# A change to a kernel

A Trainium2 kernel in Tile for eight cores. Each change is traced through the code before it is run; then its result is given, and at the end why.

## The inputs

From the reference program:

~~~python
kernel_name = 'mk_decoder_postln_d1_seqx_r8_cc8c5e'
~~~

The reference program's inputs, by name, type and shape, before any split over the cores:

~~~text
x: bfloat16 [32, 64, 256]
ctx_2048: bfloat16 [32, 64, 256]
L0_attn_w_project: bfloat16 [768, 256]
L0_attn_w_out: bfloat16 [256, 256]
L0_xattn_Wq: bfloat16 [64, 64]
L0_xattn_bq: bfloat16 [64]
L0_xattn_Wk: bfloat16 [64, 64]
L0_xattn_bk: bfloat16 [64]
L0_xattn_Wv: bfloat16 [64, 64]
L0_xattn_bv: bfloat16 [64]
L0_xattn_Wo: bfloat16 [64, 64]
L0_xattn_bo: bfloat16 [64]
L0_ffn_w1: bfloat16 [1024, 256]
L0_ffn_b1: bfloat16 [1024]
L0_ffn_ln_g: bfloat16 [1024]
L0_ffn_ln_b: bfloat16 [1024]
L0_ffn_w2: bfloat16 [256, 1024]
L0_ffn_b2: bfloat16 [256]
~~~

## The kernel

This version passes the check below.

~~~python
import math
import numpy as np
import ml_dtypes
import concourse.bass as bass
import concourse.tile as tile
from concourse import mybir
F32 = mybir.dt.float32
BF = mybir.dt.bfloat16
F16 = mybir.dt.float16
ACT = mybir.ActivationFunctionType
ALU = mybir.AluOpType
AX = mybir.AxisListType
EPS = 1e-5
MAGIC = 1536.0
WMAGIC = 192.0
SH = ("core_a", "core_b", "hbm")
def input_shard_spec():
    return {"x": (SH, None, None), "ctx_2048": (SH, None, None)}
def _consts():
    a = np.zeros((128, 192), np.float32)
    a[:, 0:128] = np.eye(128)
    k = np.arange(128) % 64
    a[:, 128:192] = np.where(k[:, None] > np.arange(64)[None, :], -1e9, 0.0)
    c = np.zeros((128, 512), np.float32)
    kc = 8
    inv = 1.0 / 10000.0 ** (np.arange(0, kc, 2, dtype=np.float32) / kc)
    f = np.arange(256, dtype=np.float32)[:, None] * inv[None, :].astype(np.float32)
    pos = np.concatenate([f, f], axis=-1)
    cos, sin = np.cos(pos).T, np.sin(pos).T
    c[:, 0:256] = np.tile(np.concatenate([cos, sin, cos, sin]), (4, 1))
    c[:, 256:512] = np.tile(np.concatenate([cos, cos, sin, sin]), (4, 1))
    R = np.zeros((8, 8), np.float32)
    for i in range(4):
        R[i, i + 4] = -1.0
        R[i + 4, i] = 1.0
    I8 = np.eye(8, dtype=np.float32)
    e = np.zeros((64, 640), np.float32)
    for h in range(8):
        for blk, (mq, mk) in enumerate([(I8, I8), (R, I8), (I8, R), (R, R)]):
            e[8 * h:8 * h + 8, 32 * h + 8 * blk:32 * h + 8 * blk + 8] = mq.T
            e[8 * h:8 * h + 8, 256 + 32 * h + 8 * blk:256 + 32 * h + 8 * blk + 8] = mk.T
    e[:, 512:576] = np.eye(64)
    e[:, 576:640] = np.eye(64)
    return [v.astype(ml_dtypes.bfloat16) for v in (a, c, e)]
def _constf():
    c = np.zeros((128, 4), np.float32)
    par = (np.arange(128) // 16) % 2
    c[:, 0] = par == 0
    c[:, 1] = par == 1
    c[:, 2] = -0.5
    return c
FLOOR = 1e-5 * math.sqrt(EPS)
def kernel(tc, ins, outs):
    nc = tc.nc
    out = outs[0][:, :, :]
    ins = {k: v[tuple(slice(None) for _ in v.shape)] for k, v in ins.items()}
    V, S, G, PE = nc.vector, nc.scalar, nc.gpsimd, nc.tensor
    ca, cc_, ce = _consts()
    ca_d = nc.inline_tensor(ca, name="kconst_a")
    cc_d = nc.inline_tensor(cc_, name="kconst_c")
    ce_d = nc.inline_tensor(ce, name="kconst_e")
    cf_d = nc.inline_tensor(_constf(), name="kconst_f")
    with tc.sbuf_pool(name="wp", bufs=1) as wp, \
         tc.sbuf_pool(name="work", bufs=2) as wk:
        def sb(name, shape, dt=BF):
            return wp.tile(shape, dt, name=name)
        ring = [0]
        def psS(dt=F32, n=1024, k=None):
            if k is None:
                k = ring[0] % 3
                ring[0] += 1
            return pools[0].tile([128, n], dt, name="psS%d" % k, tag="S%d" % k, bufs=1)
        def psm(shape, dt=F32, tag="M"):
            return pools[0].tile(shape, dt, name="ps" + tag, tag=tag, bufs=1)
        pools = [None]
        xs = sb("xs", [128, 2, 256])
        wpj = sb("wpj", [128, 6, 256])
        wou = sb("wou", [128, 2, 256])
        ca = sb("ca", [128, 192])
        ct = sb("ct", [128, 512])
        ce = sb("ce", [64, 640])
        cf = sb("cf", [128, 4], F32)
        cx = sb("cx", [128, 2, 256])
        wq = sb("wq", [64, 4, 64])
        bi = sb("bi", [64, 4])
        w1 = sb("w1", [128, 8, 256])
        w2 = sb("w2", [128, 2, 1024])
        b1z = sb("b1z", [128, 1024])
        lg = sb("lg", [128, 1024])
        lb = sb("lb", [128, 1024])
        b2 = sb("b2", [128, 256])
        SP = nc.sync
        wpv = ins["L0_attn_w_project"].rearrange("(c p) d -> p c d", p=128)
        SP.dma_start(out=ca[:], in_=ca_d[:, :])
        S.dma_start(out=wpj[:, 0:4], in_=wpv[:, 0:4])
        SP.dma_start(out=xs[:], in_=ins["x"].flatten_outer_dims().rearrange("(p q) d -> q p d", q=128))
        S.dma_start(out=wpj[:, 4:6], in_=wpv[:, 4:6])
        nc.scalar.preload_act_table_set("natural_log_exp_and_others")
        SP.dma_start(out=cf[:], in_=cf_d[:, :])
        SP.dma_start(out=ce[:], in_=ce_d[:, :])
        SP.dma_start(out=wou[:], in_=ins["L0_attn_w_out"].rearrange("(c p) d -> p c d", p=128))
        SP.dma_start(out=cx[:], in_=ins["ctx_2048"].flatten_outer_dims().rearrange("(p q) d -> q p d", q=128))
        SP.dma_start(out=ct[:], in_=cc_d[:, :])
        SP.dma_start(out=w1[:], in_=ins["L0_ffn_w1"].rearrange("(c p) d -> p c d", p=128))
        SP.dma_start(out=w2[:], in_=ins["L0_ffn_w2"].rearrange("(c p) d -> p c d", p=128))
        for i, n in ((1, "Wk"), (0, "Wq"), (2, "Wv"), (3, "Wo")):
            G.dma_start(out=wq[:, i, :], in_=ins["L0_xattn_" + n])
        with nc.allow_non_contiguous_dma(reason="bias columns"):
            for i, n in ((1, "bk"), (0, "bq"), (2, "bv"), (3, "bo")):
                G.dma_start(out=bi[:, i:i + 1], in_=ins["L0_xattn_" + n].unsqueeze(1))
        ident, maskn = ca[:, 0:128], ca[:, 128:192]
        trq, trk = ct[:, 0:256], ct[:, 256:512]
        eqk = [ce[:, 0:256], ce[:, 256:512]]
        dup64 = ce[:, 512:640]
        mh = cf[:, 2:3]
        vab = sb("vab", [128, 2, 2, 16, 17])
        wxT = sb("wxT", [128, 2, 2, 256])
        wbd = sb("wbd", [128, 2, 128])
        dz = [sb("dz%d" % p, [128, 128]) for p in range(2)]
        v9 = [sb("v9_%d" % p, [128, 2, 2, 8, 9]) for p in range(2)]
        onesf = sb("onesf", [128, 128], F32)
        wrm = sb("wrm", [128, 512])
        V.memset(wrm[:], 0.0)
        V.memset(vab[:], 0.0)
        for p in range(2):
            V.memset(vab[0:64, p, 0, :, 16:17], 1.0)
            V.memset(vab[64:128, p, 1, :, 16:17], 1.0)
        V.memset(wxT[:], 0.0)
        V.memset(wbd[:], 0.0)
        for p in range(2):
            G.memset(v9[p][:, :, :, :, 8:9], 1.0)
        G.memset(b1z[:].bitcast(F32), 0.0)
        G.memset(onesf[:], 1.0)
        for p in range(2):
            G.memset(dz[p][:], 0.0)
        SP.dma_start(out=b1z[0:1, :], in_=ins["L0_ffn_b1"].unsqueeze(0))
        SP.dma_start(out=lg[:], in_=ins["L0_ffn_ln_g"].partition_broadcast(128))
        SP.dma_start(out=lb[:], in_=ins["L0_ffn_ln_b"].partition_broadcast(128))
        SP.dma_start(out=b2[:], in_=ins["L0_ffn_b2"].partition_broadcast(128))
        xT = [sb("xT%d" % p, [128, 2, 128]) for p in range(2)]
        wpT = sb("wpT", [128, 2, 768])
        woT = sb("woT", [128, 2, 256])
        qT = [[sb("qT%d%d" % (p, e), [128, 2, 128]) for e in range(2)] for p in range(2)]
        kT = [sb("kT%d" % p, [128, 2, 128]) for p in range(2)]
        PT = [sb("PT%d" % p, [128, 4, 4, 64]) for p in range(2)]
        rc = sb("rc", [128, 96], F32)
        rcs = rc[:, 0:32].rearrange("p (a h o) -> p a h o", a=2, o=1)
        rcx = rc[:, 32:96].rearrange("p (a b t h o) -> p a b t h o", a=2, b=2, t=2, o=1)
        x1 = [sb("x1_%d" % p, [128, 256]) for p in range(2)]
        sts = {}
        def masks(p):
            sts[p] = [psm([128, 256], tag="B%d" % j) for j in range(4)]
            for j in range(4):
                PE.matmul(sts[p][j][:].rearrange("k (a q) -> k a q", a=4), ident,
                          maskn.unsqueeze(1).to_broadcast([128, 4, 64]), start=True, stop=False, skip_group_check=True)
        def trans4(dst, src):
            for dh in range(2):
                for c in range(2):
                    PE.transpose(dst[:, dh, c * 128:(c + 1) * 128], src[:, c, dh * 128:(dh + 1) * 128], ident)
        def x_trans(p, dst):
            for dh in range(2):
                PE.transpose(dst[:, dh, :], xs[:, p, dh * 128:(dh + 1) * 128], ident)
            V.tensor_copy(xT[p][:], dst)
        def proj(p, o_, b0):
            for c in range(2):
                for dh in range(2):
                    PE.matmul(o_[:, c, :], wpT[:, dh, b0 + c * 128:b0 + (c + 1) * 128], xT[p][:, dh, :], start=dh == 0, stop=dh == 1)
        def proj_v(p, o_):
            for dh in range(2):
                PE.matmul(o_, xT[p][:, dh, :], wpT[:, dh, 512:768], start=dh == 0, stop=dh == 1)
            cp = V.tensor_copy if p == 0 else S.copy
            cp(vab[0:64, p, 0, :, 0:16], o_[0:64].rearrange("q (h c) -> q h c", c=16))
            cp(vab[64:128, p, 1, :, 0:16], o_[64:128].rearrange("q (h c) -> q h c", c=16))
        def scores(p):
            for c in range(2):
                for par in range(2):
                    for bb in range(2):
                        for j in range(4):
                            o = (c * 2 + par) * 64
                            PE.matmul(sts[p][j][64 * bb:64 * bb + 64, o:o + 64],
                                      kT[p][32 * j:32 * j + 32, c, 64 * bb:64 * bb + 64],
                                      qT[p][par][32 * j:32 * j + 32, c, 64 * bb:64 * bb + 64],
                                      start=False, stop=True, skip_group_check=True)
            for j in range(4):
                S.activation(PT[p][:, j].rearrange("k a q -> k (a q)"), sts[p][j][:], ACT.Exp, scale=0.25)
        def layernorm(o, s, nm):
            st6 = wk.tile([128, 6], F32, name=nm + "_st")
            mv = wk.tile([128, 2], F32, name=nm + "_mv")
            ve = wk.tile([128, 1], F32, name=nm + "_ve")
            rs = wk.tile([128, 1], F32, name=nm + "_rs")
            V.bn_stats(st6[:], s)
            V.bn_aggr(mv[:], st6[:])
            V.tensor_scalar(ve[:], mv[:, 1:2], EPS, None, ALU.add)
            G.tensor_tensor(rs[:], ve[:], mh, ALU.pow)
            yield
            V.tensor_scalar(o, s, mv[:, 0:1], rs[:], ALU.subtract, ALU.mult)
            return mv, rs
        def self_tail(p, tags="MMM"):
            o = psm([128, 16, 17], tag=tags[0])
            for h in range(16):
                c, j, par = h // 8, (h % 8) // 2, h % 2
                for bb in range(2):
                    PE.matmul(o[64 * bb:64 * bb + 64, h], PT[p][:, j, c * 2 + par, :], vab[:, p, bb, h], start=True, stop=True)
            yield
            att = wk.tile([128, 16, 16], BF, name="att")
            V.reciprocal(rcs[:, p], o[:, :, 16:17])
            V.tensor_tensor(att[:], o[:, :, 0:16], rcs[:, p].to_broadcast([128, 16, 16]), ALU.mult)
            yield
            af = att[:].rearrange("q h c -> q (h c)")
            t = psm([128, 2, 128], BF, tag=tags[1])
            for dh in range(2):
                PE.transpose(t[:, dh, :], af[:, dh * 128:(dh + 1) * 128], ident)
            aT = wk.tile([128, 2, 128], BF, name="aT")
            V.tensor_copy(aT[:], t[:])
            yield
            t = psm([128, 256], tag=tags[2])
            for dh in range(2):
                PE.matmul(t[:], aT[:, dh, :], woT[:, dh, :], start=dh == 0, stop=dh == 1)
            s1 = wk.tile([128, 256], F32, name="s1")
            V.tensor_tensor(s1[:], t[:], xs[:, p, :], ALU.add)
            yield from layernorm(x1[p][:], s1[:], "ln1")
        bx = sb("bx", [128, 5], F32)
        bvd = sb("bvd", [128, 1])
        KS = [[sb("KS%d%d" % (p, g), [128, 2, 256]) for g in range(2)] for p in range(2)]
        QS = [[sb("QS%d%d" % (p, g), [128, 2, 256]) for g in range(2)] for p in range(2)]
        def cross_wx(i, t):
            for half in range(2):
                PE.matmul(t[64 * half:64 * half + 64, :], wq[:, i, :], eqk[i], start=True, stop=True)
            S.copy(wxT[0:64, i, 0, :], t[0:64, :])
            S.copy(wxT[64:128, i, 1, :], t[64:128, :])
        def cross_wbd(t):
            for i in range(2):
                for half in range(2):
                    PE.matmul(t[64 * half:64 * half + 64, i, :], wq[:, 2 + i, :], ident[0:64, 0:64], start=True, stop=True)
            S.copy(wbd[0:64, :, 0:64], t[0:64])
            S.copy(wbd[64:128, :, 64:128], t[64:128])
        def cross_bias(t):
            for i in range(2):
                for g in range(2):
                    PE.matmul(t[:, 2 * i + g:2 * i + g + 1], eqk[i][:, g * 128:(g + 1) * 128], bi[:, i:i + 1], start=True, stop=True)
            PE.matmul(t[:, 4:5], dup64, bi[:, 2:3], start=True, stop=True)
            S.copy(bx[:, 0:4], t[:, 0:4])
            S.copy(bvd[:], t[:, 4:5])
        def cross_bias_o(t):
            PE.matmul(t[:], wbd[:, 1, :], bvd[:], start=True, stop=False)
            PE.matmul(t[:], dup64, bi[:, 3:4], start=False, stop=True)
            V.tensor_copy(bx[:, 4:5], t[:])
        def rope_mm(t, i, g, src):
            for bb in range(2):
                PE.matmul(t[:, bb, :], wxT[:, i, bb, g * 128:(g + 1) * 128], src, start=True, stop=True)
        def ks_stt(p, g, t):
            V.scalar_tensor_tensor(KS[p][g][:], t, bx[:, 2 + g:3 + g], trk.unsqueeze(1).to_broadcast([128, 2, 256]), ALU.add, ALU.mult)
        def ks_evac(p, g, t):
            kb = wk.tile([128, 2, 256], BF, name="kb")
            S.activation(kb[:], t, ACT.Identity, bias=bx[:, 2 + g:3 + g])
            G.tensor_tensor(KS[p][g][:], kb[:], trk.unsqueeze(1).to_broadcast([128, 2, 256]), ALU.mult)
        def qs_evac(p, g, t, bbs=(0, 1)):
            for bb in bbs:
                V.scalar_tensor_tensor(QS[p][g][:, bb, :], t[:, bb, :], bx[:, g:g + 1], trq, ALU.add, ALU.mult)
        def v_mm(p, t):
            for sc in range(2):
                PE.matmul(t[:, sc].rearrange("p b c -> p (b c)"), cx[:, p, sc * 128:(sc + 1) * 128], wbd[:, 0, :], start=True, stop=True)
        def v_evac(p, t):
            V.tensor_copy(v9[p][:, :, :, :, 0:8].rearrange("s k b h c -> s (k b) h c"), t[:].rearrange("s k b (h c) -> s (k b) h c", c=8))
        isq = 1.0 / math.sqrt(8.0)
        on = [sb("on%d" % p, [128, 256]) for p in range(2)]
        ont = [sb("ont%d" % p, [128, 2, 2, 8, 8]) for p in range(2)]
        x2 = [sb("x2_%d" % p, [128, 256]) for p in range(2)]
        accs = {}
        sct, pts = {}, {}
        def unit(u):
            return u // 8, u // 4 % 2, 2 * (u % 2), u // 2 % 2
        def scores_x(b):
            for u in (2 * b, 2 * b + 1):
                sct[u] = psS().rearrange("s (j c t) -> s j c t", j=2, c=2)
            p, bb, _, g = unit(2 * b)
            for sc in range(2):
                for j in range(4):
                    PE.matmul(sct[2 * b + j // 2][:, j % 2, sc, :], KS[p][g][32 * j:32 * j + 32, bb, sc * 128:(sc + 1) * 128],
                              QS[p][g][32 * j:32 * j + 32, bb, :], start=True, stop=True)
        def exp_x(u):
            pts[u] = wk.tile([128, 2, 2, 256], BF, name="pt", bufs=8)
            S.activation(pts[u][:], sct[u][:], ACT.Exp, scale=isq)
        def pv_heads(p, bb, h, pt):
            for tb in range(2):
                for sc in range(2):
                    PE.matmul(accs[p, bb][:, tb, h, :], pt[:, sc, tb * 128:(tb + 1) * 128], v9[p][:, sc, bb, h, :], start=sc == 0, stop=sc == 1)
        def norm_x(p, bb):
            acc = accs[p, bb]
            V.reciprocal(rcx[:, p, bb], acc[:, :, :, 8:9])
            V.tensor_tensor(ont[p][:, :, bb], acc[:, :, :, 0:8], rcx[:, p, bb].to_broadcast([128, 2, 8, 8]), ALU.mult)
        def pv_x(u):
            p, bb, j0, g = unit(u)
            if u % 4 == 0:
                accs[p, bb] = psm([128, 2, 8, 9], tag="A")
            for jj in range(2):
                pv_heads(p, bb, 4 * g + j0 + jj, pts[u][:, jj])
            if u % 4 == 3:
                norm_x(p, bb)
        lnst = {}
        def cross_tail(p):
            t = psm([128, 256], BF)
            for tb in range(2):
                PE.transpose(t[:, tb * 128:(tb + 1) * 128], ont[p][:, tb].rearrange("t b h c -> t (b h c)"), ident)
            V.tensor_copy(on[p][:], t[:])
            yield
            t = psm([128, 256])
            PE.matmul(t[:], wbd[:, 1, :], on[p][:], start=True, stop=True)
            s2 = wk.tile([128, 256], F32, name="s2")
            V.scalar_tensor_tensor(s2[:], t[:], bx[:, 4:5], x1[p][:], ALU.add, ALU.add)
            lnst[p] = yield from layernorm(x2[p][:], s2[:], "ln2")
        onesb = sb("onesb", [128, 1])
        G.memset(onesb[:], 1.0)
        wa = [sb("wa%d" % i, [128, 2048]) for i in range(2)]
        mw = sb("mw", [128, 2], F32)
        iw = sb("iw", [128, 2], F32)
        w1T = sb("w1T", [128, 2, 1024])
        w2T = sb("w2T", [128, 8, 256])
        identh = sb("identh", [128, 128], F16)
        wfl = [w1[:].rearrange("p c d -> p (c d)"), w2[:].rearrange("p c d -> p (c d)")]
        wz = [sb("wz%d" % i, [128, 2048]) for i in range(2)]
        def w_abs(i, k, eng):
            ks, U16 = slice(k * 1024, (k + 1) * 1024), mybir.dt.uint16
            eng.tensor_scalar(wa[i][:, ks].bitcast(U16), wfl[i][:, ks].bitcast(U16), 0x7FFF, None, ALU.bitwise_and)
        def w_scale(i, tag):
            t = psm([128, 1], tag=tag)
            for c in range(16):
                PE.matmul(t[:], wa[i][:, c * 128:(c + 1) * 128], onesb[:], start=c == 0, stop=c == 15)
            wt = wk.tile([128, 1], F32, name="wt")
            V.tensor_copy(wt[:], t[:])
            yield
            t = psm([128, 1], tag=tag)
            PE.matmul(t[:], onesf[:], wt[:], start=True, stop=True)
            V.tensor_scalar(mw[:, i:i + 1], t[:], 1.0 / 262144.0, 1e-5, ALU.mult, ALU.max)
            V.reciprocal(iw[:, i:i + 1], mw[:, i:i + 1])
        wcs = {}
        def w_q1(i, k):
            ks = slice(k * 1024, (k + 1) * 1024)
            wcs[i, k] = wk.tile([128, 1024], BF, name="wc", bufs=4)
            G.tensor_scalar(wcs[i, k][:], wfl[i][:, ks], iw[:, i:i + 1], WMAGIC, ALU.mult, ALU.add)
        def w_q2(i, k):
            ks = slice(k * 1024, (k + 1) * 1024)
            V.tensor_scalar(wz[i][:, ks], wcs[i, k][:], WMAGIC - 1.0, WMAGIC + 1.0, ALU.max, ALU.min)
        def w_trans(i, q, t):
            for c in range(8):
                if i == 0:
                    src = wz[0][:, c * 256 + q * 128:c * 256 + q * 128 + 128]
                else:
                    ic, dd = q * 4 + c // 2, c % 2
                    src = wz[1][:, dd * 1024 + ic * 128:dd * 1024 + ic * 128 + 128]
                PE.transpose(t[:, c * 128:(c + 1) * 128], src, ident)
        def w_evac(i, q, t):
            dst = w1T[:, q, :] if i == 0 else w2T[:, q * 4:(q + 1) * 4, :].rearrange("p c d -> p (c d)")
            V.tensor_scalar(dst, t, WMAGIC, None, ALU.subtract)
        def w1_trans(q):
            t = psm([128, 1024], BF)
            w_trans(0, q, t)
            w_evac(0, q, t[:])
        every = [sb("every0", [128, 8, 258]), sb("every1", [128, 8, 256])]
        mine = [sb("mine0", [128, 258]), sb("mine1", [128, 256])]
        def col(nm):
            return wk.tile([128, 1], F32, name=nm)
        hs = [slice(0, 512), slice(512, 1024)]
        fst = [{}, {}]
        def ffn_quant(p):
            F = fst[p]
            mv, rs = lnst[p]
            ms, rr, am, tq, qs, a, dq, hdq, idq = [col("f%d" % i) for i in range(9)]
            V.tensor_reduce(am[:], x2[p][:], AX.X, ALU.max, apply_absolute_value=True)
            V.tensor_scalar(tq[:], am[:], FLOOR, 1.0 / 127.0, ALU.max, ALU.mult)
            V.reciprocal(qs[:], tq[:])
            xq = wk.tile([128, 256], F16, name="xq")
            V.scalar_tensor_tensor(ms[:], rs[:], mv[:, 1:2], rs[:], ALU.mult, ALU.mult)
            V.tensor_scalar(xq[:], x2[p][:], qs[:], MAGIC, ALU.mult, ALU.add)
            V.tensor_scalar(ms[:], ms[:], EPS, None, ALU.add)
            G.tensor_tensor(rr[:], ms[:], mh, ALU.pow)
            yield
            t = psm([128, 2, 128], F16)
            for dh in range(2):
                PE.transpose(t[:, dh, :], xq[:, dh * 128:(dh + 1) * 128], identh[:])
            xqT = wk.tile([128, 2, 128], BF, name="xqT")
            V.tensor_scalar(xqT[:], t[:], MAGIC, 127.0, ALU.subtract, ALU.min)
            F["xqT"] = xqT
            yield
            V.tensor_scalar(a[:], am[:], rr[:], 1e-5, ALU.mult, ALU.max)
            V.tensor_scalar(dq[:], a[:], mw[:, 0:1], 1.0 / 127.0, ALU.mult, ALU.mult)
            V.reciprocal(idq[:], dq[:])
            V.tensor_scalar(hdq[:], dq[:], 0.5, None, ALU.mult)
            V.tensor_copy(dz[p][:, 0:1], idq[:])
            t = psm([128, 128], BF)
            PE.transpose(t[:], dz[p][:], ident)
            dzT = wk.tile([128, 128], BF, name="dzT")
            yield
            V.tensor_copy(dzT[:], t[:])
            F.update(dzT=dzT, hdq=hdq)
        def ffn_u(p):
            fst[p]["u"] = psS(k=1 + p)
        def warm_on(t, n):
            for _ in range(n):
                PE.matmul(t, wrm[:, 0:128], wrm[:, 0:t.shape[-1]], start=True, stop=True)
        def ffn_mm1a(p, hh=(0, 1)):
            F = fst[p]
            for h in [hs[i] for i in hh]:
                for dh in range(2):
                    PE.matmul(F["u"][:, h], F["xqT"][:, dh, :], w1T[:, dh, h], start=dh == 0, stop=False)
        def ffn_mm1b(p):
            F = fst[p]
            for h in hs:
                PE.matmul(F["u"][:, h], F["dzT"][:], b1z[:, h], start=False, stop=True)
        def ffn_act(p):
            F = fst[p]
            u, hdq = F["u"], F["hdq"]
            th = wk.tile([128, 1024], F32, name="th")
            sl = wk.tile([128, 1024], F32, name="sl")
            ge = wk.tile([128, 1024], BF, name="ge")
            st = wk.tile([128, 2, 6], F32, name="fst")
            for h in hs:
                S.activation(th[:, h], u[:, h], ACT.Tanh, scale=hdq[:])
            for h in hs:
                yield
                V.scalar_tensor_tensor(sl[:, h], th[:, h], 1.0, u[:, h], ALU.add, ALU.mult)
                S.activation(ge[:, h], sl[:, h], ACT.Gelu, scale=hdq[:])
            for i, h in enumerate(hs):
                yield
                V.bn_stats(st[:, i, :], ge[:, h])
            mv2 = wk.tile([128, 2], F32, name="fmv")
            V.bn_aggr(mv2[:], st[:].rearrange("p a b -> p (a b)"))
            ve, r2, ssq, am2, tq2, qs2, rr2, a2, dq2 = [col("g%d" % i) for i in range(9)]
            V.tensor_scalar(ve[:], mv2[:, 1:2], EPS, None, ALU.add)
            G.tensor_tensor(r2[:], ve[:], mh, ALU.pow)
            x2b = wk.tile([128, 256], BF, name="x2b")
            G.tensor_tensor(x2b[:], x2[p][:], b2[:], ALU.add)
            yield
            z = wk.tile([128, 1024], BF, name="z")
            y = wk.tile([128, 1024], BF, name="y")
            if p == 0:
                nb = col("nb")
                V.tensor_scalar(nb[:], mv2[:, 0:1], r2[:], -1.0, ALU.mult, ALU.mult)
                S.activation(z[:], ge[:], ACT.Identity, scale=r2[:], bias=nb[:])
                yield
                V.tensor_tensor(z[:], z[:], lg[:], ALU.mult)
                V.tensor_tensor(y[:], z[:], lb[:], ALU.add)
            else:
                V.scalar_tensor_tensor(z[:], ge[:], mv2[:, 0:1], lg[:], ALU.subtract, ALU.mult)
                yield
                V.scalar_tensor_tensor(y[:], z[:], r2[:], lb[:], ALU.mult, ALU.add)
            sq = wk.tile([128, 1024], BF, name="sq")
            S.activation(sq[:], y[:], ACT.Square, accum_out=ssq[:])
            yield
            V.tensor_reduce(am2[:], y[:], AX.X, ALU.max, apply_absolute_value=True)
            V.tensor_scalar(tq2[:], am2[:], FLOOR, 1.0 / 127.0, ALU.max, ALU.mult)
            V.reciprocal(qs2[:], tq2[:])
            yq = wk.tile([128, 1024], F16, name="yq")
            yqT = wk.tile([128, 1024], BF, name="yqT")
            o = psm([128, 256], tag="A")
            warm_on(o[:], 10 * p)
            ts = [psS(F16, 512, k=0), psm([128, 512], F16)]
            for i, h in enumerate(hs):
                V.tensor_scalar(yq[:, h], y[:, h], qs2[:], MAGIC, ALU.mult, ALU.add)
                for c in range(4):
                    cc = slice(i * 512 + c * 128, i * 512 + (c + 1) * 128)
                    PE.transpose(ts[i][:, c * 128:(c + 1) * 128], yq[:, cc], identh[:])
            V.tensor_scalar(ssq[:], ssq[:], 1.0 / 1024.0, EPS, ALU.mult, ALU.add)
            G.tensor_tensor(rr2[:], ssq[:], mh, ALU.pow)
            yield
            for i, h in enumerate(hs):
                V.tensor_scalar(yqT[:, h], ts[i][:], MAGIC, 127.0, ALU.subtract, ALU.min)
                for c in range(4 * i, 4 * i + 4):
                    PE.matmul(o[:], yqT[:, c * 128:(c + 1) * 128], w2T[:, c, :], start=c == 0, stop=c == 7)
            V.tensor_scalar(a2[:], am2[:], rr2[:], 1e-5, ALU.mult, ALU.max)
            V.tensor_scalar(dq2[:], a2[:], mw[:, 1:2], 1.0 / 127.0, ALU.mult, ALU.mult)
            yield
            s3 = wk.tile([128, 256], F32, name="s3")
            V.scalar_tensor_tensor(s3[:], o[:], dq2[:], x2b[:], ALU.mult, ALU.add)
            yield from layernorm(mine[p][:, 0:256], s3[:], "ln3")
        def exchange(p):
            with tc.collective(replica_groups=[list(range(8))], shared_outs=[every[p][:]], sems=1) as cc:
                (recv,) = cc.sems
                inc = cc.remote_dma_broadcast_einops(every[p][:], mine[p][:], remote_sem=recv, repeat="R p f -> S p R f")
                cc.wait_inc(recv, inc, acquire=[every[p][:]])
            nc.sync.dma_start(out=out.flatten_outer_dims().rearrange("(r p q) d -> p q r d", r=8, p=2)[p], in_=every[p][:, :, 0:256])
        cnt = sb("cnt", [128, 2], F32)
        okc = sb("okc", [128, 2], F32)
        unsafe = sb("unsafe", [128, 1], mybir.dt.int32)
        def check_ranges():
            cj = wk.tile([128, 96], BF, name="cj")
            V.tensor_scalar(cj[:], rc[:], 1e25, 0.0, ALU.is_le, ALU.add, accum_out=cnt[:, 0:1])
            V.tensor_scalar(cj[:], rc[:], 1e-25, 0.0, ALU.is_ge, ALU.add, accum_out=cnt[:, 1:2])
            V.tensor_reduce(okc[:, 0:1], cnt[:], AX.X, ALU.add)
            V.tensor_scalar(mine[0][:, 256:258], okc[:, 0:1].to_broadcast([128, 2]), 191.5, None, ALU.is_ge)
        def gather_flag():
            V.tensor_reduce(okc[:, 1:2], every[0][:, :, 256], AX.X, ALU.add)
            t = psm([128, 1], tag="S2")
            PE.matmul(t[:], onesf[:], okc[:, 1:2], start=True, stop=True)
            V.tensor_scalar(unsafe[:], t[:], 1023.5, None, ALU.is_lt)
        def recompute():
            nm = sb("nm", [128, 4, 32])
            V.memset(nm[:], 0.0)
            def sel(j, i, n):
                return ident[32 * j:32 * j + 32, 32 * j + i:32 * j + i + 1].to_broadcast([32, n])
            def neg_max_T():
                t = psm([128, 128], BF, "M")
                PE.transpose(t[:], nm[:].rearrange("p j i -> p (j i)"), ident)
                nmT = wk.tile([128, 128], BF, name="nmT")
                V.tensor_copy(nmT[:], t[:])
                return nmT
            for p in range(2):
                for j in range(4):
                    t = psm([128, 4, 64], tag="S%d" % (j % 3))
                    for a_ in range(4):
                        for bb in range(2):
                            o = t[64 * bb:64 * bb + 64, a_, :]
                            PE.matmul(o, maskn, ident[:, 0:64], start=True, stop=False, skip_group_check=True)
                            PE.matmul(o, qT[p][a_ % 2][32 * j:32 * j + 32, a_ // 2, 64 * bb:64 * bb + 64],
                                      kT[p][32 * j:32 * j + 32, a_ // 2, 64 * bb:64 * bb + 64], start=False, stop=True, skip_group_check=True)
                    V.tensor_reduce(nm[:, j, 0:4], t[:], AX.X, ALU.max, negate=True)
                nmT = neg_max_T()
                for j in range(4):
                    t = psm([128, 256], tag="S%d" % (j % 3))
                    PE.matmul(t[:].rearrange("k (a q) -> k a q", a=4), ident,
                              maskn.unsqueeze(1).to_broadcast([128, 4, 64]), start=True, stop=False, skip_group_check=True)
                    for a_ in range(4):
                        for bb in range(2):
                            o = t[64 * bb:64 * bb + 64, 64 * a_:64 * a_ + 64]
                            PE.matmul(o, kT[p][32 * j:32 * j + 32, a_ // 2, 64 * bb:64 * bb + 64],
                                      qT[p][a_ % 2][32 * j:32 * j + 32, a_ // 2, 64 * bb:64 * bb + 64], start=False, stop=False, skip_group_check=True)
                            PE.matmul(o, sel(j, a_, 64), nmT[32 * j:32 * j + 32, 64 * bb:64 * bb + 64], start=False, stop=True, skip_group_check=True)
                    S.activation(PT[p][:, j].rearrange("k a q -> k (a q)"), t[:], ACT.Exp, scale=0.25)
                run(self_tail(p))
                for g in range(2):
                    qa = psm([128, 2, 256])
                    rope_mm(qa, 0, g, x1[p][:])
                    qs_evac(p, g, qa)
                for bb in range(2):
                    for h in range(8):
                        g, j = h // 4, h % 4
                        t = psm([128, 2, 256], tag="S%d" % (h % 3))
                        for c in range(2):
                            PE.matmul(t[:, c, :], QS[p][g][32 * j:32 * j + 32, bb, c * 128:(c + 1) * 128], KS[p][g][32 * j:32 * j + 32, bb, :],
                                      start=True, stop=True)
                        V.tensor_reduce(nm[:, j, 2 * g:2 * g + 2], t[:], AX.X, ALU.max, negate=True)
                    nmT = neg_max_T()
                    accs[p, bb] = psm([128, 2, 8, 9], tag="A")
                    for h in range(8):
                        g, j = h // 4, h % 4
                        t = psm([128, 2, 256], tag="S%d" % (h % 3))
                        for sc in range(2):
                            PE.matmul(t[:, sc, :], KS[p][g][32 * j:32 * j + 32, bb, sc * 128:(sc + 1) * 128],
                                      QS[p][g][32 * j:32 * j + 32, bb, :], start=True, stop=False, skip_group_check=True)
                            for c in range(2):
                                PE.matmul(t[:, sc, c * 128:(c + 1) * 128], sel(j, 2 * g + c, 128), nmT[32 * j:32 * j + 32, :], start=False, stop=True, skip_group_check=True)
                        pt = wk.tile([128, 2, 256], BF, name="ptf")
                        S.activation(pt[:], t[:], ACT.Exp, scale=isq)
                        pv_heads(p, bb, h, pt)
                    norm_x(p, bb)
                run(cross_tail(p))
                run(ffn_quant(p))
                ffn_u(p)
                ffn_mm1a(p)
                ffn_mm1b(p)
                run(ffn_act(p))
            for p in range(2):
                exchange(p)
        def run(gen, n=99):
            for _ in range(n):
                if next(gen, "end") == "end":
                    return
        E = mybir.EngineType
        def warm(n, cols=512, tag="B0"):
            wt_ = psm([128, 512], tag=tag)
            for _ in range(n):
                PE.matmul(wt_[:, 0:cols], wrm[:, 0:128], wrm[:, 0:cols], start=True, stop=True)
        with tc.manual_schedule(engines={E.PE, E.Activation, E.DVE, E.Pool}):
          with tc.psum_pool(name="ps1", bufs=1) as ps1:
            pools[0] = ps1
            T2 = [128, 2, 256]
            warm(5)
            masks(0)
            mt = psm([128, 2, 128], BF, "B4")
            x_trans(0, mt[:])
            tq_ = psm(T2, BF, "B5")
            trans4(tq_, wpj[:, 0:2])
            S.copy(wpT[:, :, 0:256], tq_[:])
            tk_ = psm(T2, BF, "B6")
            trans4(tk_, wpj[:, 2:4])
            V.tensor_copy(wpT[:, :, 256:512], tk_[:])
            q0 = psm([128, 2, 128], tag="B4")
            proj(0, q0, 0)
            S.activation(qT[0][0][:], q0[:], ACT.Copy, scale=cf[:, 0:1])
            tv_ = psm(T2, BF, "B7")
            trans4(tv_, wpj[:, 4:6])
            k0 = psm([128, 2, 128], tag="B5")
            proj(0, k0, 256)
            V.tensor_copy(kT[0][:], k0[:])
            V.tensor_scalar(qT[0][1][:], q0[:], cf[:, 1:2], None, ALU.mult)
            S.copy(wpT[:, :, 512:768], tv_[:])
            xt1 = psm([128, 2, 128], BF, "B6")
            x_trans(1, xt1[:])
            scores(0)
            v0 = psm([128, 256], tag="B7")
            proj_v(0, v0[:])
            q1 = psm([128, 2, 128], tag="B4")
            proj(1, q1, 0)
            k1 = psm([128, 2, 128], tag="B5")
            proj(1, k1, 256)
            V.tensor_scalar(qT[1][1][:], q1[:], cf[:, 1:2], None, ALU.mult)
            to_ = psm(T2, BF, "B6")
            trans4(to_, wou)
            st0 = self_tail(0, ("B7", "B4", "B5"))
            run(st0, 1)
            S.activation(qT[1][0][:], q1[:], ACT.Copy, scale=cf[:, 0:1])
            S.copy(woT[:], to_)
            run(st0, 1)
            V.tensor_copy(kT[1][:], k1[:])
            wx = psm([128, 256], tag="B0")
            cross_wx(1, wx[:])
            wx = psm([128, 256], tag="B1")
            cross_wx(0, wx[:])
            bt = psm([128, 2, 64], tag="B2")
            cross_wbd(bt)
            run(st0, 1)
            w_abs(0, 0, V)
            w_abs(0, 1, V)
            cbt = psm([128, 5], tag="B3")
            cross_bias(cbt)
            ks0 = psm(T2, tag="B6")
            rope_mm(ks0, 1, 0, cx[:, 0, :])
            run(st0, 1)
            ks_stt(0, 0, ks0[:])
            ks1 = psm(T2, tag="B7")
            rope_mm(ks1, 1, 1, cx[:, 0, :])
            ks_evac(0, 1, ks1[:])
            masks(1)
            vp0 = psm([128, 2, 2, 64], tag="B4")
            v_mm(0, vp0)
            scores(1)
            ks2 = psm(T2, tag="B5")
            rope_mm(ks2, 1, 0, cx[:, 1, :])
            ks_evac(1, 0, ks2[:])
            ks3 = psm(T2, tag="B7")
            rope_mm(ks3, 1, 1, cx[:, 1, :])
            v1t = psm([128, 256], tag="B0")
            proj_v(1, v1t[:])
            ks_evac(1, 1, ks3[:])
            run(st0)
            v_evac(0, vp0)
            qa = psm(T2, tag="B6")
            rope_mm(qa, 0, 0, x1[0][:])
            qb = psm(T2, tag="B5")
            rope_mm(qb, 0, 1, x1[0][:])
            for bb in range(2):
                qs_evac(0, 0, qa, (bb,))
                qs_evac(0, 1, qb, (bb,))
          with tc.psum_pool(name="ps2", bufs=1, reuse_waits="tile") as ps2:
            pools[0] = ps2
            ring[0] = 0
            st1, ct0, fq0 = self_tail(1), cross_tail(0), ffn_quant(0)
            def rope_q(g):
                t = psm(T2)
                rope_mm(t, 0, g, x1[1][:])
                qs_evac(1, g, t)
            def v_pair1():
                t = psm([128, 2, 2, 64], tag="A")
                v_mm(1, t)
                v_evac(1, t)
            ws0, ws1 = w_scale(0, "A"), w_scale(1, "M")
            pv = lambda b: (pv_x(2 * b), pv_x(2 * b + 1))
            plan = {
                0: [lambda: w_abs(1, 0, V), v_pair1, lambda: run(st1, 1), lambda: w_abs(1, 1, V),
                    lambda: run(st1, 1)],
                1: [lambda: run(ws0, 1), lambda: run(st1), lambda: run(ws0), lambda: pv(0), lambda: w_q1(0, 0), lambda: w_q1(0, 1),
                    lambda: V.tensor_copy(identh[:], ident)],
                2: [lambda: rope_q(0), lambda: pv(1)],
                3: [lambda: rope_q(1), lambda: pv(2), lambda: w_q2(0, 0), lambda: cross_bias_o(psm([128, 1]))],
                4: [lambda: pv(3), lambda: w_q2(0, 1), lambda: w1_trans(0)],
                5: [lambda: run(ct0, 2), lambda: pv(4), lambda: w1_trans(1)],
                6: [lambda: run(ws1, 1), lambda: run(ct0), lambda: pv(5), lambda: run(ws1, 1), lambda: w_q1(1, 0), lambda: w_q1(1, 1)],
                7: [lambda: run(fq0, 2), lambda: pv(6)],
            }
            scores_x(0)
            run(st1, 2)
            for b in range(8):
                if b < 7:
                    scores_x(b + 1)
                exp_x(2 * b)
                exp_x(2 * b + 1)
                for f in plan[b]:
                    f()
            nc.scalar.preload_act_table_set("gelu_and_others")
            ffn_u(0)
            pv(7)
            ffn_mm1a(0, (0,))
            fa0 = ffn_act(0)
            fa1 = ffn_act(1)
            ct1 = cross_tail(1)
            run(ct1, 1)
            ffn_mm1a(0, (1,))
            run(ct1, 1)
            run(fq0)
            ffn_mm1b(0)
            run(fa0, 1)
            run(ct1)
            w_q2(1, 0)
            w_q2(1, 1)
            w2p = psS(BF, 2048, k=0)
            w_trans(1, 0, w2p[:, 0:1024])
            w_trans(1, 1, w2p[:, 1024:2048])
            ffn_u(1)
            warm_on(fst[1]["u"][:, 0:512], 4)
            fq1 = ffn_quant(1)
            run(fq1, 1)
            run(fa0, 1)
            run(fq1, 1)
            w_evac(1, 0, w2p[:, 0:1024])
            ffn_mm1a(1)
            run(fa0, 1)
            run(fq1, 1)
            w_evac(1, 1, w2p[:, 1024:2048])
            run(fq1)
            ffn_mm1b(1)
            run(fa1, 1)
            check_ranges()
            run(fa0, 2)
            run(fa1, 2)
            run(fa0, 1)
            run(fa1, 1)
            run(fa0, 1)
            run(fa1, 1)
            run(fa0, 1)
            run(fa0, 1)
            run(fa1, 1)
            run(fa0, 1)
            run(fa1, 1)
            run(fa0)
            exchange(0)
            run(fa1)
            gather_flag()
            exchange(1)
        rv = nc.values_load(unsafe[0:1, 0:1], min_val=0, max_val=1)
        with tc.If(rv > 0):
            with tc.psum_pool(name="ps3", bufs=1) as ps3:
                pools[0] = ps3
                recompute()
~~~

## The check

Each version is built for the chip and then run in the instruction-level simulator with its race detector on. The run must end, and the outputs must be finite and agree with the reference within bounds. A version can fail by a data race, a semaphore race, a deadlock, NaN or inf, wrong values, a read of memory that it has not written, or a refusal by the build. The simulator fills memory that was never written with NaN and refuses most reads of bytes that still belong to an earlier tile. Tile gives a tile its slot at its first write; tiles of one tag take their slots in the order in which the code first writes them, while other ready work may be reordered; a deadlock over slots is found when the kernel is built. The race detector takes semaphore waits and drains, with what follows from them, as order. Queue order serves between TensorE's matmuls and transposes, except in the row-tile case below; on another engine it does not order a compute instruction's write after an earlier compute instruction's read, whatever the distance. It also counts as data races, when nothing orders them, two engines on one PSUM bank and 32-partition quadrant, reads included; two matmuls from different row tiles of one tiling mode into one bank and quadrant; and two Pool instructions in which different Q7 cores both read or both write the same 16 partitions, the cores being counted from each operand's start partition. A wait on an engine's compute instruction covers its earlier compute instructions. Most reads of SBUF or PSUM bytes last written under another tensor's name are refused, padding included.

## Change 1, to the kernel above

~~~diff
--- before.py
+++ after.py
@@ -322,17 +322,18 @@
         def w_abs(i, k, eng):
             ks, U16 = slice(k * 1024, (k + 1) * 1024), mybir.dt.uint16
             eng.tensor_scalar(wa[i][:, ks].bitcast(U16), wfl[i][:, ks].bitcast(U16), 0x7FFF, None, ALU.bitwise_and)
-        def w_scale(i, tag):
-            t = psm([128, 1], tag=tag)
-            for c in range(16):
-                PE.matmul(t[:], wa[i][:, c * 128:(c + 1) * 128], onesb[:], start=c == 0, stop=c == 15)
-            wt = wk.tile([128, 1], F32, name="wt")
+        def w_scales():
+            t = psm([128, 2], tag="A")
+            for i in range(2):
+                for c in range(16):
+                    PE.matmul(t[:, i:i + 1], wa[i][:, c * 128:(c + 1) * 128], onesb[:], start=c == 0, stop=c == 15)
+            wt = wk.tile([128, 2], F32, name="wt")
             V.tensor_copy(wt[:], t[:])
             yield
-            t = psm([128, 1], tag=tag)
+            t = psm([128, 2], tag="A")
             PE.matmul(t[:], onesf[:], wt[:], start=True, stop=True)
-            V.tensor_scalar(mw[:, i:i + 1], t[:], 1.0 / 262144.0, 1e-5, ALU.mult, ALU.max)
-            V.reciprocal(iw[:, i:i + 1], mw[:, i:i + 1])
+            V.tensor_scalar(mw[:], t[:], 1.0 / 262144.0, 1e-5, ALU.mult, ALU.max)
+            V.reciprocal(iw[:], mw[:])
         wcs = {}
         def w_q1(i, k):
             ks = slice(k * 1024, (k + 1) * 1024)
@@ -370,15 +371,15 @@
             V.tensor_scalar(tq[:], am[:], FLOOR, 1.0 / 127.0, ALU.max, ALU.mult)
             V.reciprocal(qs[:], tq[:])
             xq = wk.tile([128, 256], F16, name="xq")
-            V.scalar_tensor_tensor(ms[:], rs[:], mv[:, 1:2], rs[:], ALU.mult, ALU.mult)
             V.tensor_scalar(xq[:], x2[p][:], qs[:], MAGIC, ALU.mult, ALU.add)
-            V.tensor_scalar(ms[:], ms[:], EPS, None, ALU.add)
-            G.tensor_tensor(rr[:], ms[:], mh, ALU.pow)
             yield
             t = psm([128, 2, 128], F16)
             for dh in range(2):
                 PE.transpose(t[:, dh, :], xq[:, dh * 128:(dh + 1) * 128], identh[:])
             xqT = wk.tile([128, 2, 128], BF, name="xqT")
+            V.scalar_tensor_tensor(ms[:], rs[:], mv[:, 1:2], rs[:], ALU.mult, ALU.mult)
+            V.tensor_scalar(ms[:], ms[:], EPS, None, ALU.add)
+            G.tensor_tensor(rr[:], ms[:], mh, ALU.pow)
             V.tensor_scalar(xqT[:], t[:], MAGIC, 127.0, ALU.subtract, ALU.min)
             F["xqT"] = xqT
             yield
@@ -663,19 +664,19 @@
                 t = psm([128, 2, 2, 64], tag="A")
                 v_mm(1, t)
                 v_evac(1, t)
-            ws0, ws1 = w_scale(0, "A"), w_scale(1, "M")
+            wss = w_scales()
             pv = lambda b: (pv_x(2 * b), pv_x(2 * b + 1))
             plan = {
                 0: [lambda: w_abs(1, 0, V), v_pair1, lambda: run(st1, 1), lambda: w_abs(1, 1, V),
                     lambda: run(st1, 1)],
-                1: [lambda: run(ws0, 1), lambda: run(st1), lambda: run(ws0), lambda: pv(0), lambda: w_q1(0, 0), lambda: w_q1(0, 1),
+                1: [lambda: run(wss, 1), lambda: run(st1)],
+                2: [lambda: rope_q(0), lambda: run(wss), lambda: [w_q1(i, k) for i in range(2) for k in range(2)], lambda: pv(0),
                     lambda: V.tensor_copy(identh[:], ident)],
-                2: [lambda: rope_q(0), lambda: pv(1)],
-                3: [lambda: rope_q(1), lambda: pv(2), lambda: w_q2(0, 0), lambda: cross_bias_o(psm([128, 1]))],
-                4: [lambda: pv(3), lambda: w_q2(0, 1), lambda: w1_trans(0)],
-                5: [lambda: run(ct0, 2), lambda: pv(4), lambda: w1_trans(1)],
-                6: [lambda: run(ws1, 1), lambda: run(ct0), lambda: pv(5), lambda: run(ws1, 1), lambda: w_q1(1, 0), lambda: w_q1(1, 1)],
-                7: [lambda: run(fq0, 2), lambda: pv(6)],
+                3: [lambda: pv(1), lambda: rope_q(1), lambda: pv(2), lambda: cross_bias_o(psm([128, 1]))],
+                4: [lambda: w_q2(0, 0), lambda: w_q2(0, 1), lambda: pv(3), lambda: w1_trans(0)],
+                5: [lambda: run(ct0, 1), lambda: pv(4), lambda: run(ct0, 1)],
+                6: [lambda: w1_trans(1), lambda: run(ct0), lambda: pv(5), lambda: w_q2(1, 0), lambda: run(fq0, 1)],
+                7: [lambda: run(fq0, 1), lambda: pv(6), lambda: w_q2(1, 1)],
             }
             scores_x(0)
             run(st1, 2)
@@ -688,41 +689,34 @@
                     f()
             nc.scalar.preload_act_table_set("gelu_and_others")
             ffn_u(0)
+            fa0, fa1 = ffn_act(0), ffn_act(1)
+            ct1, fq1 = cross_tail(1), ffn_quant(1)
             pv(7)
             ffn_mm1a(0, (0,))
-            fa0 = ffn_act(0)
-            fa1 = ffn_act(1)
-            ct1 = cross_tail(1)
             run(ct1, 1)
+            run(fq0)
             ffn_mm1a(0, (1,))
             run(ct1, 1)
-            run(fq0)
             ffn_mm1b(0)
             run(fa0, 1)
+            run(fa0, 1)
             run(ct1)
-            w_q2(1, 0)
-            w_q2(1, 1)
+            ffn_u(1)
+            run(fq1, 2)
+            ffn_mm1a(1)
+            run(fq1)
+            ffn_mm1b(1)
+            run(fa1, 1)
+            run(fa0, 1)
             w2p = psS(BF, 2048, k=0)
             w_trans(1, 0, w2p[:, 0:1024])
             w_trans(1, 1, w2p[:, 1024:2048])
-            ffn_u(1)
-            warm_on(fst[1]["u"][:, 0:512], 4)
-            fq1 = ffn_quant(1)
-            run(fq1, 1)
-            run(fa0, 1)
-            run(fq1, 1)
             w_evac(1, 0, w2p[:, 0:1024])
-            ffn_mm1a(1)
-            run(fa0, 1)
-            run(fq1, 1)
-            w_evac(1, 1, w2p[:, 1024:2048])
-            run(fq1)
-            ffn_mm1b(1)
-            run(fa1, 1)
             check_ranges()
             run(fa0, 2)
             run(fa1, 2)
             run(fa0, 1)
+            w_evac(1, 1, w2p[:, 1024:2048])
             run(fa1, 1)
             run(fa0, 1)
             run(fa1, 1)
~~~

### Trace

1. The hunks, in order.
 - `w_scale(i, tag)` becomes `w_scales()`: one PSUM tile [128, 2] of tag A for both weights, `wt` [128, 2], and `mw`/`iw` written whole.
 - `ffn_quant`: the three instructions that make `ms` and `rr` move from the first segment to the second, behind the transposes into tag M.
 - `plan`: `wss` replaces `ws0`/`ws1`; pv(0) moves to trip 2 and pv(1) to trip 3; all four `w_q1` calls go to trip 2; `w_q2`, `w1_trans`, `ct0` and `fq0` shift. Tags M and A, `wc`, `pt`.
 - After the loop: `fq0`, `ct1`, `fq1`, `fa0` and `fa1` interleave differently; `warm_on` on `fst[1]["u"]` goes; `w2p` (S0) is taken later; `w_evac(1, 1)` goes after the sixth segment of `fa0`.

2. `w_scales` arithmetic. Sixteen matmuls with i=0 go to column 0, start at c=0 and stop at c=15, then sixteen go to column 1. Does the second `start` spoil column 0? By the Trainium skill's PSUM page, a first matmul clears the written bits over the bank and leaves the data. Group 0 has its last addition before group 1 opens, so column 0 keeps its sum. `V.tensor_copy(wt[:], t[:])` reads two written columns. The ones matmul gives [128, 2]; the scalar operations act per column as before, and `iw[:, i:i+1]` is filled for both i.

3. Who fills `wa`? `w_abs(0, *)` ran in ps1; `w_abs(1, 0)` and `w_abs(1, 1)` are in trip 0. `run(wss, 1)` is in trip 1, so all 4096 columns exist. No call to `w_scale` is left. `wt` grows by 4 bytes per partition; space needs no sum.

4. Tag A, one slot. The first writes run: `v_pair1` (trip 0), first `wss` tile (trip 1), second `wss` tile (trip 2), accs[0,0] at pv(0) (trip 2), accs[0,1] at pv(2) (trip 3), accs[1,0] at pv(4), accs[1,1] at pv(6), then `o` of `fa0` and of `fa1`. Could the second `wss` tile be first written while an accumulator is live? `run(wss)` stands before `pv(0)` in trip 2, and its V readers are queued before any norm. accs[0,0] is last read by `norm_x` in unit 3, inside pv(1); pv(2) follows in the same trip, after `rope_q(1)`. No holder waits on a later first write.

5. Tag M. Before the loop: `o` of `st1`, read by V. Trip 0: the transposes and then the output matmul of `st1`, read by `aT` and `s1`. Trip 1: `run(st1)` finishes x1[1] with no new M tile. Trip 2: `rope_q(0)`. Trip 3: `rope_q(1)`, then `cross_bias_o`. Trip 4: `w1_trans(0)`. Trip 5: the two M tiles of `ct0`. Trip 6: `w1_trans(1)`. Trip 7: the transposes of `fq0`. Each is read by V within its own call before the next is written, so no two overlap.

6. Does QS[1] arrive before the scores for p=1? `scores_x(4)` is issued at the head of trip 3, g=0, needing QS[1][0] from `rope_q(0)` in trip 2. `scores_x(5)` is at the head of trip 4, g=1, needing QS[1][1] from trip 3. Both precede in code order. x1[1] is complete in trip 1.

7. Can the later pv calls close a cycle through `pt` (8 slots) and S0–S2? In trip b, `scores_x(b+1)` on TensorE waits for exp of unit 2b, whose slot is that of unit 2b-8, freed by pv(b-4). At b=4 that is pv(0), issued in trip 2; at b=5 pv(1), trip 3; at b=7 pv(3), trip 4. All stand earlier in the TensorE order. The activation queue has only exps in the loop. No cycle.

8. `wc` has 4 slots and trip 2 makes four tiles with no earlier user outstanding: (0,0), (0,1), (1,0), (1,1). Pool needs `iw`, from V in `run(wss)`, queued ahead. `w_q2(0, *)` precedes `w1_trans(0)` in trip 4, and `w1_trans` reads columns of both halves of wz[0], which are both written. `w_q2(1, 0)` in trip 6 and `w_q2(1, 1)` in trip 7 precede `w_trans(1, *)`. `identh` is written in trip 2, first used in trip 7.

9. `ct0` and `fq0`. ont[0] has both bb after pv(3) in trip 4; `ct0` starts in trip 5. `bx[:, 4:5]` is written in trip 3, read in trip 5. Is `lnst[0]` set when `fq0` begins? `run(ct0)` in trip 6 exhausts the generator, setting `lnst[0]`, and `run(fq0, 1)` comes after it. In `ffn_quant`, `rr` is now written in segment two and read by `a` in segment three. `rs` and `mv` have two slots, so the LN2 of p=1 does not displace those of p=0.

10. After the loop. u0..u15 use S0, S1, S2 in turn; unit 13 left S1, unit 14 S2, unit 15 S0. `ffn_u(0)` takes S1 and `ffn_u(1)` S2, both after the exps. M: `ct1` transposes (read by `on`), the dz transpose of `fq0` (read by `dzT` inside `run(fq0)`), the `ct1` matmul, then two tiles of `fq1`. V meets each reader before what follows. `lnst[1]` is set by `run(ct1)` before `run(fq1, 2)`. ont[1] is whole after pv(7). Does losing `warm_on` leave u1 unwritten? `ffn_mm1a(1)` has `start=dh == 0` on both halves and `ffn_mm1b(1)` closes them, so no.

11. Segment counts. Before `check_ranges`, `fa0` has had 1+1+1 = 3 runs and `fa1` 1, equal to before. `w2p` in S0 is written after unit 15's exp; `w_evac(1, 0)` reads it, and `w_evac(1, 1)` stands after segment 6 of `fa0`. `ts[0]` takes S0 in segment 8, after both evacuations, and w2T is read in segment 9. Is `rc` complete at `check_ranges`? pv(7) and `st1` are earlier, so all 96 columns are there.

12. Ordering of accesses: no new PSUM tile is shared by engines outside Tile's bank tracking, the new column matmuls use the full 128 rows, and every moved Pool operand starts at partition 0, so no core pairing changes.

13. Weighing: no place followed to a failure. The riskiest new access is the shared [128, 2] accumulation; it closes because group 0 ends at `stop=c == 15` before group 1 clears bits, and data survive. Next is slot order on A, closed by `run(wss)` standing before `pv(0)`. The forecast is a pass.

Verdict before the run: it passes the check (chance of passing: 90 in 100).

### Result

The version passed the check.

## Why change 1 passed

A near version deadlocked:

~~~text
concourse.bass_interp.DeadlockException: Deadlock detected!
Tile psM_951 (needed by I-952, InstMatmult from kernel.py::304) is waiting for a slot of tag 'M' of pool 'ps2' (bufs=1); all of that tag's slots are held by psM_908.
If the tiles on a line above must be live at the same time, raise bufs= for their tag or give some of them another tag.
Core 0, ins I-953, InstMatmult from kernel.py::304 deadlocked waiting for instruction I-952, InstMatmult from kernel.py::304 to start in instruction I-953
Core 0, ins I-954, InstTensorCopy from kernel.py::305 deadlocked waiting for instruction I-953, InstMatmult from kernel.py::304 to complete in instruction I-954
[cut]
~~~

From that version to this one:

~~~diff
--- before.py
+++ after.py
@@ -677,5 +677,5 @@
                 5: [lambda: run(ct0, 1), lambda: pv(4), lambda: run(ct0, 1)],
                 6: [lambda: w1_trans(1), lambda: run(ct0), lambda: pv(5), lambda: w_q2(1, 0), lambda: run(fq0, 1)],
-                7: [lambda: run(fq0, 2), lambda: pv(6), lambda: w_q2(1, 1)],
+                7: [lambda: run(fq0, 1), lambda: pv(6), lambda: w_q2(1, 1)],
             }
             scores_x(0)
~~~

The place that the near version shows to be close to failing is tag M of `ps2`, one slot (`bufs=1`). The third segment of `ffn_quant` writes an M tile with `PE.transpose(t[:], dz[p][:], ident)`, then yields. Its only reader, `V.tensor_copy(dzT[:], t[:])`, is in the fourth segment. No other M tile whose own reader stands ahead of that copy in the manual vector order may be first written between the two.

This version runs `fq0` once in trip 6 and once in trip 7, so it stops after the second segment, whose M tile `V.tensor_scalar(xqT[:], t[:], ...)` has already read. After the loop `run(ct1, 1)` takes and frees M, and `run(fq0)` issues the transpose and its copy with no M tile between.

The near version has `run(fq0, 2)` in trip 7, three segments in all. The dz tile is the last M tile written before `run(ct1, 1)`, so it is `psM_908`, and it holds M while its copy waits for `run(fq0)`. `run(ct1, 1)` comes first. Its two transposes and copy fit the message's two `InstMatmult` (I-952, I-953) and `InstTensorCopy` (I-954). The copy that would free M is later in the manual vector order than I-954, so the wait closes on itself.

The rule, one slot until its readers are done, comes from the message and the code. The build found it, so nothing reached a chip.

The trace in hindsight. The forecast was right. Step 10 decided it: it lists the M tiles after the loop in order, as far as those of `fq1`, with the dz transpose, read "inside run(fq0)", behind the `ct1` transposes, and that order is exactly what the near version breaks. Step 5 covers M within the loop, ending with the `fq0` transposes in trip 7. The list in step 10 leaves out the later M tiles `ts[1]` of `fa0` and `fa1`, which are also written one segment before their reader; they are safe because segments 8 and 9 of `fa0` run back to back and those of `fa1` run inside the last `run(fa1)`. Step 13 calls the shared [128, 2] accumulation and tag A the main risks, while the near run shows that tag M was one generator segment from a deadlock. The pass settles, for the checker, the doubts of steps 4, 7 and 11 on slots of A, `pt` and S0.

To carry over. When generator segments are re-interleaved over a one-slot PSUM tag, find each segment that writes a tile and yields before its reader, and check that no other tile of that tag is first written before that reader's segment if the reader stands behind work that needs the new tile.
